# A change to a kernel

A Trainium2 kernel in Tile. Each change is traced through the code before it is run; then its result is given, and at the end why.

## The inputs

From the reference program:

~~~python
kernel_name = 'mk_recurrent_d2_jaxref_r4_2f8faf'
~~~

The reference program's inputs, by name, type and shape:

~~~text
L0_attn_x: float32 [2, 2048, 256]
L0_attn_qkv_w: float32 [256, 768]
L0_attn_qkv_b: float32 [768]
L0_attn_rq_w: float32 [256, 64]
L0_attn_rq_b: float32 [64]
L0_attn_rkv_w: float32 [256, 128]
L0_attn_rkv_b: float32 [128]
L0_attn_rout_w: float32 [64, 256]
L0_attn_rout_b: float32 [256]
L0_attn_out_w: float32 [256, 256]
L0_attn_out_b: float32 [256]
L0_attn_gl_w: float32 [16, 1]
L0_attn_gr_w: float32 [16, 1]
L0_ffn_Wr: float32 [8, 256]
L0_ffn_W1: float32 [8, 256, 1024]
L0_ffn_b1: float32 [8, 1024]
L0_ffn_Wo: float32 [1024, 256]
L0_ffn_bo: float32 [256]
L0_ffn_gamma: float32 [256]
L0_ffn_beta: float32 [256]
L1_attn_ln1_g: float32 [256]
L1_attn_ln1_b: float32 [256]
L1_attn_w_qkv: float32 [256, 768]
L1_attn_b_qkv: float32 [768]
L1_attn_w_out: float32 [256, 256]
L1_attn_b_out: float32 [256]
L1_attn_ln2_g: float32 [256]
L1_attn_ln2_b: float32 [256]
L1_attn_w1: float32 [256, 1024]
L1_attn_b1: float32 [1024]
L1_attn_w2: float32 [1024, 256]
L1_attn_b2: float32 [256]
L1_ffn_wqkv: float32 [2, 256, 1536]
L1_ffn_q_scale: float32 [2, 64]
L1_ffn_k_scale: float32 [2, 64]
L1_ffn_wo: float32 [2, 512, 256]
L1_ffn_ln_g: float32 [2, 256]
L1_ffn_ln_b: float32 [2, 256]
L1_ffn_w1: float32 [2, 256, 1364]
L1_ffn_b1: float32 [2, 1364]
L1_ffn_w2: float32 [2, 682, 256]
L1_ffn_b2: float32 [2, 256]
~~~

## The kernel

This version passes the check below. Parts that the changes do not touch are left out, as marked.

~~~python
from contextlib import ExitStack
import concourse.bass as bass
import concourse.tile as tile
from concourse import mybir
from concourse._compat import with_exitstack
F32 = mybir.dt.float32
AF = mybir.ActivationFunctionType
ALU = mybir.AluOpType
AX = mybir.AxisListType
P = 128
B, S, D = 2, 2048, 256
NT = B * S // P
TPB = S // P
GT = 4
GW = GT * P
NG = NT // GT
GPB = NG // B
E, FF = 8, 1024
I32 = mybir.dt.int32
FT = NT + E - 1
DH, INNER, HID = 64, 512, 682
HC = 6
BIG = 1e30
CAP = 1e29
@with_exitstack
def kernel_body(ctx: ExitStack, tc: tile.TileContext, io: dict, col: dict):
    nc = tc.nc
    ordered = {e.engine for e in (nc.tensor, nc.vector, nc.scalar, nc.gpsimd)}
    PS = bass.MemoryType.PSUM
    def sb(pool, shape, tag, bufs=None):
        kw = {} if bufs is None else {"bufs": bufs}
        return pool.tile(list(shape), F32, name=tag, tag=tag, **kw)
    const = ctx.enter_context(tc.tile_pool(name="const", bufs=1, side="left"))
    ps = ctx.enter_context(tc.tile_pool(name="ps", bufs=2, space=PS))
    def bank(tag):
        return ps.tile([P, 512], F32, name=tag, tag=tag, bufs=4 if tag == "s" else 2)
# ... lines 37 to 44 left out
    def cc(name, i=0, p=P):
        return cols[0:p, col[name] + i : col[name] + i + 1]
    rmem = ctx.enter_context(tc.tile_pool(name="rmem", bufs=1, space=bass.MemoryType.DRAM))
    rows_r, rows_s = (
        rmem.tile([B * S, D], F32, name=n).rearrange("(n p) d -> p n d", p=P) for n in ("rows_r", "rows_s")
    )
    ysort = rmem.tile([FT * P, D], F32, name="ysort")
    ati = const.tile([P, NT], I32, name="ati", tag="ati")
    def copy(i, out, in_):
        if i % 2:
            nc.scalar.copy(out, in_)
        else:
            nc.vector.tensor_copy(out, in_)
    def bc(ap, axis, shape):
        return ap.unsqueeze(axis).to_broadcast(list(shape))
    def ln_moments(pool, mv, i, pieces):
        st = sb(pool, [P, 2, 6], "ln_st", 2)
        for j, piece in enumerate(pieces):
            nc.vector.bn_stats(st[:, j, :], piece)
        nc.vector.bn_aggr(mv[:, i, :], st[:, 0 : len(pieces), :].rearrange("p a b -> p (a b)"))
    def ln_rsqrt(rs, mv, eps):
        n = mv.shape[1]
        nc.gpsimd.tensor_scalar(rs, mv[:, :, 1], eps, 1.0, ALU.add, ALU.mult)
        nc.gpsimd.tensor_tensor(rs, rs, nhalf[:, 0:n], ALU.pow)
    def normalize(out, in_, mv, rs, i):
        nc.vector.tensor_scalar(out, in_, mv[:, i, 0:1], rs[:, i : i + 1], ALU.subtract, ALU.mult)
    def in_turn(*lanes):
        order = []
        for i, (a, b, lane) in enumerate(lanes):
            total, at = sum(w for w, _ in lane), 0.0
            for w, do in lane:
                order.append((a + (b - a) * (at + w / 2) / total, i, len(order), do))
                at += w
        for _, _, _, do in sorted(order, key=lambda x: x[:3]):
            do()
    def soften(pr, sc, mask, mn):
        nc.vector.tensor_tensor_reduce(pr, sc, mask, 1.0, CAP, ALU.add, ALU.min, mn)
# ... lines 82 to 126 left out
    def collect16(pts, strips, acc, blk, nk, vs):
        for k in range(nk):
            for v in range(2):
                for pt, s in zip(pts, strips):
                    nc.tensor.matmul(
                        acc[v][32 * s : 32 * s + 32, blk, :],
                        lhsT=vs[k][64 * v : 64 * v + 64, 32 * s : 32 * s + 32],
                        rhs=pt[64 * v : 64 * v + 64, k, :],
                        start=(k == 0),
                        stop=(k == nk - 1),
                    )
    def sums():
        return [bank("acc").rearrange("p (b q) -> p b q", q=P) for _ in range(2)]
    def sums_out(pool, acc):
        aT = sb(pool, [P, 2, 2, P], "aT", 2)
        for v in range(2):
            copy(v, aT[:, v, :, :], acc[v][:, 0:2, :])
        return aT
# ... lines 145 to 159 left out
    def project_q(hT, w, q, bq, c):
        mm = bank("s")
        for k in range(2):
            nc.tensor.matmul(mm, lhsT=w[:, k, c * P : (c + 1) * P], rhs=hT[:, k, :], start=(k == 0), stop=(k == 1))
        m3 = mm.rearrange("p (b q) -> p b q", q=64)
        be, bo = bq
        nc.scalar.activation(q[:, c, :, 0, :], m3, AF.Identity, bias=be[:, c : c + 1], scale=cc("even"))
        nc.vector.tensor_scalar(q[:, c, :, 1, :], m3, cc("odd"), bo[:, c : c + 1], ALU.mult, ALU.add)
    def project_k(hT, w, kT, bk, c):
        mm = bank("s")
        for k in range(2):
            nc.tensor.matmul(
                mm, lhsT=w[:, k, D + c * P : D + (c + 1) * P], rhs=hT[:, k, :], start=(k == 0), stop=(k == 1)
            )
        if c:
            nc.scalar.activation(kT[:, c, P:], mm, AF.Identity, bias=cc(bk, c))
        else:
            nc.vector.tensor_scalar(kT[:, c, P:], mm, cc(bk, c), None, ALU.add)
    def project_v(pool, hT, w, bv, t):
# ... lines 179 to 192 left out
    def masked_biases(pool, name):
        be = sb(pool, [P, 2], "bqe", 1)
        bo = sb(pool, [P, 2], "bqo", 1)
        b = cols[:, col[name] : col[name] + 2]
        nc.vector.tensor_scalar(be, b, cc("even"), None, ALU.mult)
        nc.vector.tensor_scalar(bo, b, cc("odd"), None, ALU.mult)
        return be, bo
    def turned_out(pool, o):
        tp = bank("tp")
        for b in range(2):
            nc.tensor.transpose(tp[:, b * P : (b + 1) * P], o[:, b, :], ident)
        oT = sb(pool, [P, 2, 2, 64], "oT")
        nc.scalar.copy(oT.rearrange("p e b q -> p b e q"), tp[:, 0 : 2 * P].rearrange("p (b e q) -> p b e q", b=2, e=2))
        return oT
    def times_out(oT, w):
        mm = bank("s")[:, 0:D]
        for e in range(2):
            nc.tensor.matmul(
                mm, lhsT=oT[:, e, :, :].rearrange("p b q -> p (b q)"), rhs=w[:, e, :], start=(e == 0), stop=(e == 1)
            )
        return mm
    def load_halves(pool, name):
        n = io[name].shape[-1]
        t = sb(pool, [P, n], name, 1)
        for h in range(2):
            nc.sync.dma_start(t[64 * h : 64 * h + 64, :], io[name][h : h + 1, :].to_broadcast([64, n]))
        return t
    def load_rows(pool, name):
        t = sb(pool, [P, io[name].shape[-1]], name, 1)
        nc.sync.dma_start(t, io[name].to_broadcast([P, io[name].shape[-1]]))
        return t
    xin = io["L0_attn_x"].rearrange("b (n p) d -> p (b n) d", p=P)
    with ExitStack() as l0_ctx, tc.manual_schedule(engines=ordered):
        def pool(name, bufs, side, ctx=l0_ctx):
            return ctx.enter_context(tc.tile_pool(name=name, bufs=bufs, side=side))
        dram = l0_ctx.enter_context(tc.tile_pool(name="dram", bufs=1, space=bass.MemoryType.DRAM))
# ... lines 229 to 231 left out
        exi = l0.tile([P, FT], I32, name="exi", tag="exi")
        xsort = dram.tile([FT * P, D], F32, name="xsort")
# ... lines 234 to 259 left out
        before = cst_a[:, 520:648]
# ... lines 261 to 273 left out
        nc.vector.tensor_scalar(brq[:, 0:1], cc("a_brq", p=64), cc("even", p=64), None, ALU.mult)
        nc.vector.tensor_scalar(brq[:, 1:2], cc("a_brq", p=64), cc("odd", p=64), None, ALU.mult)
        def prep(g):
            d = {}
# ... lines 278 to 280 left out
            def moments(t):
                if not t:
                    d["mv"] = sb(xp, [P, GT, 2], "ln_mv", 3)
                    d["rs"] = sb(xp, [P, GT], "ln_rs", 3)
                ln_moments(xp, d["mv"], t, [xg[:, t, :]])
            def turn(c):
                tp = bank("tp")
                for t in range(GT):
                    nc.tensor.transpose(tp[:, t * P : (t + 1) * P], xg[:, t, c * P : (c + 1) * P], ident)
                copy(c, xT[:, c, :], tp)
# ... lines 291 to 315 left out
            def two(shape, tag):
                return [sb(xp, shape, f"{tag}{i}") for i in range(2)]
            def ranks():
                ones = sb(xp, [P, P], "ones")
                nc.vector.memset(ones, 1.0)
                d["rank"] = sb(xp, [P, NT, E], "rank")
                d["total"] = sb(xp, [P, NT, E], "total")
                for name, m in (("rank", before), ("total", ones)):
                    mm = bank("s")[:, 0 : NT * E]
                    nc.tensor.matmul(mm, lhsT=m, rhs=flat, start=True, stop=True)
                    nc.vector.tensor_copy(d[name].rearrange("p t e -> p (t e)"), mm)
# ... lines 327 to 355 left out
            def places_of():
                row = d["row"]
                nc.vector.tensor_tensor(row, d["upto"], d["total"], ALU.subtract)
                nc.vector.tensor_tensor(row, row, d["rank"], ALU.add)
                nc.vector.tensor_tensor(row, row, bc(d["first"], 1, [P, NT, E]), ALU.add)
                nc.vector.tensor_tensor(row, row, oh, ALU.mult)
                at = sb(xp, [P, NT], "at")
                nc.vector.tensor_reduce(at, row, AX.X, ALU.add)
                nc.vector.tensor_copy(ati, at)
            def experts_of():
                past = sb(xp, [P, FT, E], "past")
                nc.vector.tensor_tensor(past, bc(places, 2, [P, FT, E]), bc(d["end"], 1, [P, FT, E]), ALU.is_ge)
                ex = sb(xp, [P, FT], "ex")
                nc.vector.tensor_reduce(ex, past, AX.X, ALU.add)
                nc.vector.tensor_scalar(ex, ex, float(E - 1), None, ALU.min)
                nc.vector.tensor_copy(exi, ex)
            return [(1, ranks), (1, running), (1, ends), (1, places_of), (1, experts_of)]
        def send(t):
            nc.gpsimd.indirect_dma_start(
                xsort, bass.IndirectOffsetOnAxis(ap=ati[:, t : t + 1], axis=0), xn[:, t, :], None
            )
        pm = []
        sorted_tiles = {}
        def open_experts():
            x_ctx.close()
            pm.append(pool("pm", 1, "right"))
        def expert_load(i):
            e = nc.sync.value_load(exi[0:1, i : i + 1], min_val=0, max_val=E - 1)
            d = sorted_tiles[i] = {}
            d["w"] = sb(pm[0], [P, 2 * FF + FF // P], "w1", 3)
            nc.sync.dma_start(d["w"], io["W1b"][bass.ds(e, 1), :, :].rearrange("o p n -> p (o n)"))
            d["xs"] = sb(pm[0], [P, D], "xs", 3)
            nc.sync.dma_start(d["xs"], xsort[i * P : (i + 1) * P, :])
        def expert(i):
# ... lines 390 to 421 left out
            def second(half):
                if not half:
                    d["mm"] = bank("s")
                mm, n = d["mm"], FF // P // 2
# ... lines 426 to 436 left out
            def end():
                y = d["y"]
                normalize(y, y, d["mv"], d["rs"], 0)
                nc.gpsimd.tensor_tensor(y, y, gamma, ALU.mult)
                nc.gpsimd.tensor_tensor(y, y, beta, ALU.add)
                nc.sync.dma_start(ysort[i * P : (i + 1) * P, :], y)
# ... lines 443 to 459 left out
        def head(g):
            d = groups[g] = {}
            gi = g % GPB
            nl = 16 * gi
            xT = xTa[:, :, g * GW : (g + 1) * GW]
            def begin():
                d["q"] = sb(pa, [P, 2, 2 * GT, 2, 64], "q")
                d["kT"] = sb(pa, [P, 2, P + GW], "kT")
                d["rq"] = sb(pa, [64, 2 * GT, 2, 64], "rq")
                d["pooled"] = sb(pa, [P, 2, 64], "pooled")
                d["rk"] = sb(pa, [64, 64], "rk")
                d["rv"] = sb(pa, [P, 32], "rv")
                if gi:
                    nc.gpsimd.tensor_copy(d["kT"][:, :, 0:P], groups[g - 1]["kT"][:, :, GW:])
                    nc.gpsimd.tensor_copy(d["pooled"], groups[g - 1]["pooled"])
                    nc.gpsimd.tensor_copy(d["rk"], groups[g - 1]["rk"])
                else:
                    nc.gpsimd.memset(d["pooled"], 0.0)
                    nc.gpsimd.memset(d["rk"], 0.0)
            def pool_tokens():
                nc.vector.tensor_reduce(
                    d["pooled"][:, :, nl : nl + 16], xT.rearrange("p k (l w) -> p k l w", w=32), AX.X, ALU.add
                )
            def latent_queries():
                mm = bank("s")
                for k in range(2):
                    nc.tensor.matmul(mm[0:64, :], lhsT=rqw[:, k, :], rhs=xT[:, k, :], start=(k == 0), stop=(k == 1))
                m3 = mm[0:64, :].rearrange("p (b q) -> p b q", q=64)
                rq = d["rq"]
                nc.scalar.activation(rq[:, :, 0, :], m3, AF.Identity, bias=brq[:, 0:1], scale=cc("even", p=64))
                nc.vector.tensor_scalar(rq[:, :, 1, :], m3, cc("odd", p=64), brq[:, 1:2], ALU.mult, ALU.add)
            def latent_keys():
                mm = bank("s")
                pooled = d["pooled"]
                for k in range(2):
                    nc.tensor.matmul(
                        mm[0:64, 0:16],
                        lhsT=rkvw[:, k, 0:64],
                        rhs=pooled[:, k, nl : nl + 16],
                        start=(k == 0),
                        stop=(k == 1),
                    )
                nc.scalar.activation(
                    d["rk"][:, nl : nl + 16], mm[0:64, 0:16], AF.Identity, bias=cc("a_brk", p=64), scale=1.0 / 32
                )
                mm = bank("s")
                for v in range(2):
                    for k in range(2):
                        nc.tensor.matmul(
                            mm[64 * v : 64 * v + 64, 0:32],
                            lhsT=pooled[:, k, :],
                            rhs=rkvw[:, k, 64 + 32 * v : 96 + 32 * v],
                            start=(k == 0),
                            stop=(k == 1),
                        )
                nc.vector.scalar_tensor_tensor(d["rv"], mm[:, 0:32], 1.0 / 32, brv, ALU.mult, ALU.add)
            lane = [(0.5, begin), (0.5, pool_tokens)]
            lane += [(1, lambda c=c: project_q(xT, wqkv, d["q"], (bqe, bqo), c)) for c in range(2)]
            lane += [(1, lambda c=c: project_k(xT, wqkv, d["kT"], "a_bk", c)) for c in range(2)]
            return lane + [(1, latent_queries), (1, latent_keys)]
        def project_values(n):
            g, t = n // GT, n % GT
            values[n] = project_v(pa, xTa[:, :, g * GW : (g + 1) * GW], wqkv, bv, t)
# ... lines 523 to 549 left out
        def scale_latent(n):
            pr, zl = scores["latent", n]
            nc.vector.tensor_scalar(zl, zl, 1e-30, None, ALU.max)
            nc.vector.reciprocal(zl, zl)
            nc.vector.tensor_tensor(pr, pr, bc(zl, 3, [P, 2, 2, 64]), ALU.mult)
        def turn_latent(n):
            pr, _ = scores.pop(("latent", n))
            tp = bank("tp")
            for blk in range(2):
                nc.tensor.transpose(
                    tp[:, blk * P : (blk + 1) * P], pr[:, blk, :, :].rearrange("p v j -> p (v j)"), ident
                )
            pt = turns["latent", n] = sb(pa, [P, 2, P], "ptl", 2)
            nc.scalar.copy(pt.rearrange("p k q -> p (k q)"), tp[:, 0 : 2 * P])
# ... lines 564 to 574 left out
        def split(i):
            n, j = divmod(i, 4)
            return n, j // 2, ((0, 1), (2, 3))[j % 2], min(3, 2 * (n % TPB) + j // 2 + 1)
        def score(i):
            n, blk, strips, nk = split(i)
            if i % 4 == 0:
                zss[n] = sb(pa, [P, 2, 2, 4], "zs", 3)
            d = groups[n // GT]
            scores[i] = weigh16(pa, d["q"], d["kT"], 2 * (n % GT) + blk, nk, mask_a[blk], strips, zss[n], blk)
        def turn(i):
            turns[i] = turned(pa, scores.pop(i))
        def total(i):
            n, blk, strips, nk = split(i)
            keys = [(m, h) for m in (n - 1, n) for h in range(2)][blk : blk + 3][3 - nk :]
            collect16(turns.pop(i), strips, accs[n], blk, nk, [values[m][:, h, :] for m, h in keys])
        def latent_out(n):
            d = outs[n] = {}
            def take():
                d["latT"] = sb(pa, [64, 2, P], "latT")
                for v in range(2):
                    copy(v, d["latT"][32 * v : 32 * v + 32], accs[n][v][32 * v : 32 * v + 32, 2:4, :])
# ... lines 596 to 616 left out
            return take, spread
        def finish(n):
            d = outs[n]
            def take():
                acc = accs.pop(n)
                d["aT"] = sums_out(pa, acc)
                zs = zss[n]
                nc.vector.tensor_scalar(zs, zs, 1e-30, None, ALU.max)
                nc.vector.reciprocal(zs, zs)
            def divide():
                d["o"] = divided(pa, d["aT"], zss.pop(n))
            lo = lambda: d["o"].rearrange("p b v s d -> p (b v s) d")
            def weigh():
                d["g1"] = sb(pa, [P, 16, 16], "g1")
                nc.gpsimd.tensor_tensor(d["g1"], lo(), bc(gl, 1, [P, 16, 16]), ALU.mult)
                nc.gpsimd.tensor_tensor(d["g1"], d["g1"], d["g2"], ALU.add)
                nc.gpsimd.tensor_tensor(lo(), lo(), d["rem"], ALU.subtract)
            def gate():
                d["gate"] = sb(pa, [P, 16], "gate")
                nc.vector.tensor_reduce(d["gate"], d["g1"], AX.X, ALU.add)
                nc.scalar.activation(d["gate"], d["gate"], AF.Exp, scale=-1.0)
            def mix():
                nc.vector.tensor_scalar(d["gate"], d["gate"], 1.0, None, ALU.add)
                nc.vector.reciprocal(d["gate"], d["gate"])
                nc.vector.tensor_tensor(lo(), lo(), bc(d["gate"], 2, [P, 16, 16]), ALU.mult)
                nc.gpsimd.tensor_tensor(lo(), lo(), d["rem"], ALU.add)
            def back():
                d["oT"] = turned_out(pa, d["o"].rearrange("p b v s d -> p b (v s d)"))
            def out():
                s = sb(pa, [P, D], "s")
                nc.vector.tensor_tensor(s, times_out(d["oT"], outw), bout, ALU.add)
                nc.sync.dma_start(rows_s[:, n, :], s)
                del outs[n]
            return [take, divide, weigh, gate, mix, back, out]
        def attention(g):
            lane = []
            none = lambda: None
            for n in range(GT * g, GT * (g + 1)):
                take, divide, weigh, gate, mix, back, out = finish(n - 1) if n else [none] * 7
                take_latent, spread = latent_out(n)
                ahead = [none] * 4
                if n + 1 < NT:
                    ahead = [lambda f=f, n=n: f(n + 1) for f in (weigh_latent, scale_latent, turn_latent, project_values)]
                among = [
                    [[take], [divide, lambda n=n: total_latent(n)], [weigh]],
                    [[take_latent], [gate], []],
                    [[mix, spread], [ahead[0]], [back]],
                    [[ahead[3], ahead[1]], [out], [ahead[2]]],
                ]
                for j in range(4):
                    i = 4 * n + j
                    lane += [(1, lambda i=i: turn(i))] + [(0.3, f) for f in among[j][0]]
                    if i + 1 < 4 * NT:
                        lane.append((1, lambda i=i: score(i + 1)))
                    lane += [(0.3, f) for f in among[j][1]] + [(1, lambda i=i: total(i))]
                    lane += [(0.3, f) for f in among[j][2]]
            return lane
        in_turn((0, 1, prep(0)), (0.5, 1.5, prep(1)), (0.9, 1.8, head(0)))
        project_values(0)
        weigh_latent(0)
        score(0)
        scale_latent(0)
        turn_latent(0)
# ... lines 680 to 683 left out
        for g in range(NG):
            lanes = [(0, 1, attention(g))]
            if g < NG - 1:
                lanes.append((0.05, 0.75, head(g + 1)))
            if g == 0:
                lanes += [(0.3 * k, 0.3 * k + 0.35, prep(2 + k)) for k in range(3)]
            if g == 1:
                lanes += [(0.16 * k, 0.16 * k + 0.25, prep(5 + k)) for k in range(3)]
                lanes += [(0.6, 0.68, route()), (0.7, 1, sends[0:11])]
            if g == 2:
                lanes.append((0, 0.56, sends[11:]))
                lanes.append((0.57, 0.62, [(1, open_experts)] + [(1, lambda i=i: expert_load(i)) for i in range(2)]))
            share, due = [], weight * shares[g]
            while flow and (due > 0 or g == NG - 1):
                due -= flow[0][0]
                share.append(flow.pop(0))
            if share:
                lanes.append((1 - shares[g] if g == 2 else 0, shares[g] if g == NG - 1 else 1, share))
            in_turn(*lanes)
        for step in finish(NT - 1):
            step()
    wd = ctx.enter_context(tc.tile_pool(name="wd", bufs=1, side="left"))
    gres = ctx.enter_context(tc.tile_pool(name="gres", bufs=1, side="right"))
    G = sb(gres, [P, NT, D], "G")
    with tc.tile_pool(name="pd", bufs=2, side="left") as pd, tc.manual_schedule(engines=ordered):
        NR, NM = 2 * NG, 2 * NT
        wqkv, wo, w1, w2 = {}, {}, {}, {}
        def load_wqkv(l):
            wqkv[l] = sb(wd, [P, 2, 3 * INNER], "d_wqkv")
            nc.sync.dma_start(wqkv[l], io["L1_ffn_wqkv"][l].rearrange("(k p) n -> p k n", p=P))
        def load_wo(l):
            wo[l] = sb(wd, [P, INNER // P, D], "d_wo")
            nc.sync.dma_start(wo[l], io["d_wo"][l].rearrange("(k p) n -> p k n", p=P))
        def load_w12(l):
            w1[l] = sb(wd, [P, 2, 2, HC * P], "d_w1")
            nc.sync.dma_start(
                w1[l].rearrange("p k a n -> p k (a n)"), io["d_w1"][l].rearrange("(k p) n -> p k n", p=P)
            )
            w2[l] = sb(wd, [P, HC, D], "d_w2")
            nc.sync.dma_start(w2[l], io["d_w2"][l].rearrange("(k p) n -> p k n", p=P))
# ... lines 724 to 737 left out
        def head64(u):
            return slice(64 * u, 64 * u + 64)
# ... lines 740 to 782 left out
        def group(r):
            return slice((r % NG) * GT, (r % NG) * GT + GT)
        def shifted_rows(what, r):
            if (what, r) not in shifted:
                xs = shifted[what, r] = sb(pd, [P, GT, P], what)
                if r % GPB == 0:
                    nc.gpsimd.memset(xs[0:1, 0, :], 0.0)
            return shifted[what, r]
        def shift(what, r, x, t0=0, nt=GT):
            xs, h = shifted_rows(what, r), x[:, :, P:D]
            b = t0 + nt
            c = min(b, GT - 1)
            nc.sync.dma_start(xs[1:113, t0:b, :], h[0:112, t0:b, :])
            nc.sync.dma_start(xs[113:128, t0:b, :], h[112:127, t0:b, :])
            if t0 < c:
                nc.sync.dma_start(xs[0:1, t0 + 1 : c + 1, :], h[127:128, t0:c, :])
            if b == GT and r % GPB < GPB - 1:
                nc.sync.dma_start(shifted_rows(what, r + 1)[0:1, 0, :], h[127:128, GT - 1, :])
        def head(r):
            x = G[:, group(r), :]
            lane = []
            if r < NG:
                d = {}
                def fetch():
                    d["mv"] = sb(pd, [P, GT, 2], "h_mv", 2)
                    d["rs"] = sb(pd, [P, GT], "h_rs", 2)
                    nc.sync.dma_start(x, xin[:, group(r), :])
                    d["sg"] = sb(pd, [P, GT, D], "sg", 1)
                    nc.sync.dma_start(d["sg"], rows_s[:, group(r), :])
                    d["yg"] = sb(pd, [P, GT, D], "yg", 1)
                def gather(t):
                    n = r * GT + t
                    nc.gpsimd.indirect_dma_start(
                        d["yg"][:, t, :], None, ysort, bass.IndirectOffsetOnAxis(ap=ati[:, n : n + 1], axis=0)
                    )
                def residual(t):
                    nc.gpsimd.tensor_tensor(d["sg"][:, t, :], d["sg"][:, t, :], d["yg"][:, t, :], ALU.mult)
                    nc.vector.tensor_tensor(x[:, t, :], x[:, t, :], d["sg"][:, t, :], ALU.add)
                    ln_moments(pd, d["mv"], t, [x[:, t, :]])
                lane.append((0.1, fetch))
                lane += [(0.3, lambda t=t: gather(t)) for t in range(GT)]
                lane.append((3, lambda: None))
                lane.append((1, lambda: nc.scalar.activation(d["yg"], d["yg"], AF.Silu)))
                lane += [(1, lambda t=t: residual(t)) for t in range(GT)]
                lane.append((0.1, lambda: nc.sync.dma_start(rows_r[:, group(r), :], x)))
                lane.append((1, lambda: ln_rsqrt(d["rs"], d["mv"], 1e-5)))
                lane.append((2, lambda: None))
                for t in range(GT):
                    lane.append((1, lambda t=t: normalize(x[:, t, :], x[:, t, :], d["mv"], d["rs"], t)))
            lane.append((0.1, lambda: shift("xs_a", r, x)))
            def turn(c):
                if r not in heads:
                    heads[r] = sb(pd, [P, 2, GW], "hT")
                tp = bank("tp")
                for t in range(GT):
                    nc.tensor.transpose(
                        tp[:, t * P : (t + 1) * P], shifted["xs_a", r][:, t, :] if c else x[:, t, 0:P], ident
                    )
                copy(c, heads[r][:, c, :], tp)
            return lane + [(1, lambda: turn(0)), (2, lambda: None), (1, lambda: turn(1))]
        def turn_tile(m, j):
            if m < 0 or f"{j}T" in tiles[m]:
                return
            d = tiles[m]
            if j:
                dst = d["1T"] = sb(pd, [P, 4, 2 * P], "kT", 3)
                if m % TPB:
                    nc.gpsimd.tensor_copy(dst[:, :, 0:P], tiles[m - 1]["1T"][:, :, P:])
                dst = dst[:, :, P:]
            else:
                dst = d["0T"] = sb(pd, [P, 4, P], "qT", 3)
            tp = bank("tp")
            for c in range(4):
                nc.tensor.transpose(
                    tp[:, c * P : (c + 1) * P],
                    d["sq"][:, j, 2 * c : 2 * c + 2, :].rearrange("p h d -> p (h d)"),
                    ident,
                )
            copy(j, dst, tp.rearrange("p (c q) -> p c q", c=4))
        def prepare(m):
            l, r, t = m // NT, m // GT, m % GT
            d = tiles[m] = {}
            def begin():
                d["tab"] = tab = sb(pd, [P, 4, 2, 32], "tab")
                nc.gpsimd.tensor_tensor(tab, bc(base[:, m % TPB, :, :], 2, [P, 4, 2, 32]), rw[:, l], ALU.mult)
                d["qk"] = sb(pd, [P, 2, 8, DH], "scr", 5)
            def project(j):
                mm = bank("s")
                for k in range(2):
                    nc.tensor.matmul(
                        mm,
                        lhsT=heads[r][:, k, t * P : (t + 1) * P],
                        rhs=wqkv[l][:, k, j * INNER : (j + 1) * INNER],
                        start=(k == 0),
                        stop=(k == 1),
                    )
                copy(j + 1, d["qk"][:, j, :, :], mm.rearrange("p (h d) -> p h d", h=8))
            def values():
                v = d["v"] = sb(pd, [P, 2, 4, DH + 1], "v", 4)
                nc.gpsimd.memset(v[:, :, :, DH : DH + 1], 1.0)
                mm = bank("s").rearrange("p (b n) -> p b n", b=2)
                for b in range(2):
                    for k in range(2):
                        for w in range(2):
                            nc.tensor.matmul(
                                mm[64 * w : 64 * w + 64, b, :],
                                lhsT=heads[r][:, k, t * P + 64 * b : t * P + 64 * b + 64],
                                rhs=wqkv[l][:, k, 2 * INNER + 256 * w : 2 * INNER + 256 * w + 256],
                                start=(k == 0),
                                stop=(k == 1),
                            )
                nc.scalar.copy(v[:, :, :, 0:DH], mm.rearrange("p b (h d) -> p b h d", h=4))
            def square():
                d["sq"] = sb(pd, [P, 2, 8, DH], "scr", 5)
                nc.scalar.activation(d["sq"], d["qk"], AF.Square)
            def cross(hf):
                if not hf:
                    d["r2"] = sb(pd, [P, 2, 8, DH], "scr", 5)
                nc.gpsimd.tensor_tensor(
                    d["r2"][:, :, :, 32 * hf : 32 * hf + 32],
                    d["qk"][:, :, :, 32 - 32 * hf : 64 - 32 * hf],
                    bc(d["tab"][:, 2:4, hf, :], 2, [P, 2, 8, 32]),
                    ALU.mult,
                )
            def lengths():
                inv = d["inv"] = sb(pd, [P, 2, 8], "inv")
                nc.vector.tensor_reduce(inv, d["sq"], AX.X, ALU.add)
                nc.vector.tensor_scalar(inv, inv, 1e-24, None, ALU.max)
                nc.gpsimd.tensor_tensor(
                    inv.rearrange("p a h -> p (a h)"), inv.rearrange("p a h -> p (a h)"), nhalf, ALU.pow
                )
            def straight():
                nc.vector.tensor_tensor(
                    d["sq"],
                    d["qk"],
                    bc(d["tab"][:, 0:2, :, :].rearrange("p a h d -> p a (h d)"), 2, [P, 2, 8, DH]),
                    ALU.mult,
                )
            def join():
                nc.vector.tensor_tensor(d["sq"], d["sq"], d["r2"], ALU.add)
            def scale():
                nc.vector.tensor_tensor(d["sq"], d["sq"], bc(d["inv"], 3, [P, 2, 8, DH]), ALU.mult)
            return [
                (0.5, begin),
                (2, lambda: project(0)),
                (2, lambda: project(1)),
                (1, lambda: turn_tile(m - 1, 0)),
                (1, square),
                (1, lambda: turn_tile(m - 1, 1)),
                (1, lambda: cross(0)),
                (1, lengths),
                (2, values),
                (1, lambda: cross(1)),
                (1, straight),
                (1, join),
                (1, scale),
            ]
        def score(i):
            n, blk = i // 2, i % 2
            scores[i] = weigh64(tiles[n]["0T"], tiles[n]["1T"], blk, min(3, i % (2 * TPB) + 1))
        def turn_weights(i):
            turns[i] = turned(pd, scores.pop(i))
        def sum_block(i):
            n, blk = i // 2, i % 2
            if not blk:
                accs[n] = [
                    bank("acc")[:, 0 : 4 * (DH + 1)].rearrange("p (b u d) -> p b u d", b=2, u=2) for _ in range(2)
                ]
            keys = [(m, b) for m in (n - 1, n) for b in range(2)][blk : blk + 3][3 - min(3, i % (2 * TPB) + 1) :]
            collect64(turns.pop(i), accs[n], blk, [tiles[m]["v"][:, b, :, :] for m, b in keys])
        def divide(n):
            acc = accs.pop(n)
            rz = sb(pd, [P, 2, 2, 2], "rz")
            for w in range(2):
                nc.vector.tensor_copy(rz[:, w, :, :], acc[w][:, :, :, DH])
            nc.vector.reciprocal(rz, rz)
            o = outs[n] = sb(pd, [P, 2, 2, 2, DH], "o")
            for w in range(2):
                nc.vector.tensor_tensor(
                    o[:, :, :, w, :], acc[w][:, :, :, 0:DH], bc(rz[:, w, :, :], 3, [P, 2, 2, DH]), ALU.mult
                )
        def turn_out(n):
            o = outs[n]
            tp = bank("tp")
            for u in range(2):
                for b in range(2):
                    i = 2 * u + b
                    nc.tensor.transpose(
                        tp[:, i * P : (i + 1) * P], o[:, b, u, :, :].rearrange("p w d -> p (w d)"), ident
                    )
            oT = outs[n] = sb(pd, [P, 2, 2, 2, 64], "oT")
            for u in range(2):
                copy(
                    u,
                    oT[:, u, :, :, :].rearrange("p e b q -> p b e q"),
                    tp[:, u * 256 : (u + 1) * 256].rearrange("p (b e q) -> p b e q", b=2, e=2),
                )
        def project_tile(n):
            r, t = n // GT, n % GT
            oT = outs.pop(n)
            mm = bank("s")
            for c in range(4):
                nc.tensor.matmul(
                    mm[:, 0:D],
                    lhsT=oT[:, c // 2, c % 2, :, :].rearrange("p b q -> p (b q)"),
                    rhs=wo[n // NT][:, c, :],
                    start=(c == 0),
                    stop=(c == 3),
                )
            if r not in x1s:
                x1s[r] = sb(pd, [P, GT, D], "x1")
            nc.vector.tensor_tensor(x1s[r][:, t, :], mm[:, 0:D], G[:, n % NT, :], ALU.add)
            if n == NT - 1:
                load_wo(1)
        def finish(n):
            return [(0.5, lambda: divide(n)), (0.5, lambda: turn_out(n)), (1, lambda: project_tile(n))]
        def attention(r):
            lane = []
            for i in range(2 * GT * r, 2 * GT * (r + 1)):
                done = finish(i // 2 - 1) if i % 2 == 0 and i else []
                lane.append((1, lambda i=i: turn_weights(i)))
                lane += done[0:1]
                if i + 1 < 2 * NM:
                    lane.append((1, lambda i=i: score(i + 1)))
                lane += done[1:2]
                lane.append((1, lambda i=i: sum_block(i)))
                lane += done[2:3]
            return lane
        def forward(r, t0=0, nt=GT):
            d = {}
            l, g = r // NG, r % NG
            ts, w = range(t0, t0 + nt), nt * P
            def begin():
                d["x1"] = x1s[r]
                shift("xs_b", r, d["x1"], t0, nt)
                d["mv"] = sb(pd, [P, GT, 2], "f_mv", 2)
                d["rs"] = sb(pd, [P, GT], "f_rs", 2)
                d["h2"] = sb(pd, [P, GT, P], "h2", 1)
                d["h2T"] = sb(pd, [P, 2, GW], "h2T", 1)
            def moments(t):
                ln_moments(pd, d["mv"], t, [d["x1"][:, t, 0:P], shifted["xs_b", r][:, t, :]])
            def norm(t):
                xs = shifted["xs_b", r]
                normalize(d["h2"][:, t, :], d["x1"][:, t, 0:P], d["mv"], d["rs"], t)
                normalize(xs[:, t, :], xs[:, t, :], d["mv"], d["rs"], t)
            def turn(c):
                tp = bank("tp")
                for i, t in enumerate(ts):
                    nc.tensor.transpose(
                        tp[:, i * P : (i + 1) * P], shifted["xs_b", r][:, t, :] if c else d["h2"][:, t, :], ident
                    )
                out = d["h2T"][:, c, 0:w]
                if c:
                    nc.scalar.activation(out, tp[:, 0:w], AF.Identity, bias=cc(f"d_lb{l}", c), scale=cc(f"d_lg{l}", c))
                else:
                    nc.vector.tensor_scalar(out, tp[:, 0:w], cc(f"d_lg{l}", c), cc(f"d_lb{l}", c), ALU.mult, ALU.add)
            def widen(cs):
                if "u" not in d:
                    d["u"] = sb(pd, [P, HC, GW], "u", 1)
                for c in cs:
                    ga = []
                    for a in (1, 0):
                        mm = bank("s")[:, 0:w]
                        for k in range(2):
                            nc.tensor.matmul(
                                mm,
                                lhsT=w1[l][:, k, a, c * P : (c + 1) * P],
                                rhs=d["h2T"][:, k, 0:w],
                                start=(k == 0),
                                stop=(k == 1),
                            )
                        ga.append(mm)
                    ge = sb(pd, [P, GW], "ge")[:, 0:w]
                    nc.scalar.activation(ge, ga[0], AF.Gelu, bias=cc(f"d_b1g{l}", c))
                    nc.vector.scalar_tensor_tensor(
                        d["u"][:, c, 0:w], ga[1], cc(f"d_b1a{l}", c), ge, ALU.add, ALU.mult
                    )
            def narrow(t):
                x1, i = d["x1"][:, t, :], t - t0
                nc.gpsimd.tensor_tensor(x1, x1, rows[:, l, 0:D], ALU.add)
                mm = bank("s")
                for c in range(HC):
                    nc.tensor.matmul(
                        mm[:, 0:D],
                        lhsT=d["u"][:, c, i * P : (i + 1) * P],
                        rhs=w2[l][:, c, :],
                        start=(c == 0),
                        stop=(c == HC - 1),
                    )
                nc.vector.tensor_tensor(G[:, g * GT + t, :], mm[:, 0:D], x1, ALU.add)
            lane = [(0.1, begin), (3, lambda: None)]
            lane += [(0.7, lambda t=t: moments(t)) for t in ts]
            lane += [(1, lambda: ln_rsqrt(d["rs"][:, t0 : t0 + nt], d["mv"][:, t0 : t0 + nt, :], 1e-5))]
            lane += [(0.5, lambda: None)]
            lane += [(0.7, lambda t=t: norm(t)) for t in ts]
            lane += [(0.7, lambda c=c: turn(c)) for c in range(2)] + [(0.5, lambda: None)]
            lane += [(5, lambda: widen(range(0, 3))), (5, lambda: widen(range(3, 6)))]
            lane += [(2.5, lambda t=t: narrow(t)) for t in ts]
            if l:
                gg = G[:, g * GT + t0 : g * GT + t0 + nt, :]
                lane.append((0.5, lambda: nc.scalar.activation(gg, gg, AF.Silu)))
            if r == NG - 1:
                lane.append((0, lambda: load_w12(1)))
            return lane
        begin, *rest = head(0)
        begin[1]()
        load_rest()
        in_turn((0, 1, rest))
        in_turn((0, 1, prepare(0)), (0.8, 1.8, prepare(1)))
        score(0)
        for r in range(NR):
            lanes = [(0, 1, attention(r))]
            ahead = [prepare(m) for m in range(GT * r + 2, min(GT * r + GT + 2, NM))]
            if r == NG - 1:
                ahead.insert(2, [(0, lambda: load_wqkv(1)), (8, lambda: None)])
            if r == NR - 1:
                ahead.append([(1, lambda j=j: turn_tile(NM - 1, j)) for j in range(2)])
            lanes.append((0, 1 if r < NR - 1 else 0.5, sum(ahead, [])))
            if r < NR - 1:
                lanes.append((0, 0.45, head(r + 1)))
            if r:
                lanes.append((0.17, 1 if r < NR - 1 else 0.66, forward(r - 1)))
            if r == NR - 1:
                lanes.append((0.7, 1, forward(r, 0, 2)))
            in_turn(*lanes)
        in_turn((0, 0.5, finish(NM - 1)), (0, 1, forward(NR - 1, 2, 1)))
        in_turn((0, 1, forward(NR - 1, 3, 1)))
    cw_qkv = sb(wd, [P, 2, 3 * D], "d_wqkv")
    nc.sync.dma_start(cw_qkv, io["L1_attn_w_qkv"].rearrange("(k p) n -> p k n", p=P))
    cw_out = sb(wd, [P, 2, D], "d_wo")
    nc.sync.dma_start(cw_out, io["c_out_w"].rearrange("(k p) n -> p k n", p=P))
    w1 = sb(wd, [P, 2, 4 * D], "d_w1")
    nc.sync.dma_start(w1, io["L1_attn_w1"].rearrange("(k p) n -> p k n", p=P))
    w2 = sb(wd, [P, 8, D], "d_w2")
    nc.sync.dma_start(w2, io["L1_attn_w2"].rearrange("(k p) n -> p k n", p=P))
    with tc.tile_pool(name="pc", bufs=2, side="left") as pc, tc.manual_schedule(engines=ordered):
        rows = load_rows(pc, "rows_c")
        bout, b2 = rows[:, 0:256], rows[:, 256:512]
        bv = load_halves(pc, "halves_c")
        bq = masked_biases(pc, "c_bq")
        zero_v = sb(pc, [P, 2, P], "zero_v", 1)
        nc.vector.memset(zero_v, 0.0)
        yout = io["out"].rearrange("b (n p) d -> p (b n) d", p=P)
        groups, values, zss, accs, scores, turns, outs = {}, {}, {}, {}, {}, {}, {}
        def head(g):
            d = groups[g] = {}
            gi = g % GPB
            def fetch():
                d["rg"] = sb(pc, [P, GT, D], "rg", 3)
                nc.sync.dma_start(d["rg"], rows_r[:, g * GT : (g + 1) * GT, :])
                d["mv"] = sb(pc, [P, GT, 2], "h_mv")
                d["rs"] = sb(pc, [P, GT], "h_rs")
                d["r2"] = sb(pc, [P, GT], "h_r2")
            def scales():
                v, rs, r2 = d["mv"][:, :, 1], d["rs"], d["r2"]
                ln_rsqrt(rs, d["mv"], 1e-5)
                nc.gpsimd.tensor_tensor(r2, rs, rs, ALU.mult)
                nc.gpsimd.tensor_tensor(r2, r2, v, ALU.mult)
                nc.gpsimd.tensor_scalar(r2, r2, 1e-5, 1.0, ALU.add, ALU.mult)
                nc.gpsimd.tensor_tensor(r2, r2, nhalf[:, 0:GT], ALU.pow)
                nc.gpsimd.tensor_tensor(r2, r2, rs, ALU.mult)
            def norm(t):
                if not t:
                    d["x"] = sb(pc, [P, GT, D], "xn")
                    d["h"] = sb(pc, [P, GT, D], "h", 1)
                normalize(d["x"][:, t, :], d["rg"][:, t, :], d["mv"], d["rs"], t)
                normalize(d["h"][:, t, :], d["rg"][:, t, :], d["mv"], d["r2"], t)
                nc.gpsimd.tensor_tensor(d["x"][:, t, :], d["x"][:, t, :], bout, ALU.add)
            def turn(c):
                if not c:
                    d["hT"] = sb(pc, [P, 2, GW], "hT")
                tp = bank("tp")
                for t in range(GT):
                    nc.tensor.transpose(tp[:, t * P : (t + 1) * P], d["h"][:, t, c * P : (c + 1) * P], ident)
                affine(d["hT"][:, c, :], tp, c, "c_ln1_g", "c_ln1_b")
            def keys(c):
                if not c:
                    d["kT"] = sb(pc, [P, 2, P + GW], "kT")
                    if gi:
                        nc.gpsimd.tensor_copy(d["kT"][:, :, 64:P], groups[g - 1]["kT"][:, :, GW + 64 :])
                    else:
                        nc.gpsimd.memset(d["kT"][:, :, 64:P], 0.0)
                project_k(d["hT"], cw_qkv, d["kT"], "c_bk", c)
            def queries(c):
                if not c:
                    d["q"] = sb(pc, [P, 2, 2 * GT, 2, 64], "q")
                project_q(d["hT"], cw_qkv, d["q"], bq, c)
            lane = [(0.1, fetch), (3, lambda: None)]
            lane += [(0.7, lambda t=t: ln_moments(pc, d["mv"], t, [d["rg"][:, t, :]])) for t in range(GT)]
            lane += [(1, scales), (3, lambda: None)]
            lane += [(1, lambda t=t: norm(t)) for t in range(GT)] + [(0.5, lambda: None)]
            lane += [(1, lambda c=c: turn(c)) for c in range(2)] + [(0.5, lambda: None)]
            lane += [(2, lambda c=c: keys(c)) for c in range(2)]
            return lane + [(2, lambda c=c: queries(c)) for c in range(2)]
        def affine(out, tp, c, scale, shift):
            if c:
                nc.scalar.activation(out, tp, AF.Identity, bias=cc(shift, c), scale=cc(scale, c))
            else:
                nc.vector.tensor_scalar(out, tp, cc(scale, c), cc(shift, c), ALU.mult, ALU.add)
        def project_values(n):
            values[n] = project_v(pc, groups[n // GT]["hT"], cw_qkv, bv, n % GT)
        def score(i):
            n, strips = i // 2, ((0, 1), (2, 3))[i % 2]
            if i % 2 == 0:
                zss[n] = sb(pc, [P, 2, 2, 4], "zs", 3)
            g, zs = groups[n // GT], zss[n]
            banks = [bank("s").rearrange("p (b v n) -> p b v n", b=2, v=2) for _ in strips]
            for blk in range(2):
                bi = 2 * (n % GT) + blk
                for v in range(2):
                    for sc, st in zip(banks, strips):
                        h = slice(32 * st, 32 * st + 32)
                        nc.tensor.matmul(
                            sc[:, blk, v, :],
                            lhsT=g["q"][h, v, bi, :, :].rearrange("p e q -> p (e q)"),
                            rhs=g["kT"][h, v, 64 + 64 * bi : 192 + 64 * bi],
                            start=True,
                            stop=True,
                        )
            scores[i] = []
            for sc, st in zip(banks, strips):
                pr = sb(pc, [P, 4, 2, 64], "pr", 4)
                mn = sb(pc, [P, 2, 2], "mn", 6)
                parts = [(blk, v, pr[:, 2 * blk : 2 * blk + 2, v, :]) for blk in range(2) for v in range(2)]
                for blk, v, w in parts:
                    soften(
                        w,
                        sc[:, blk, v, :].rearrange("p (k j) -> p k j", j=64),
                        mask_c.rearrange("p (k j) -> p k j", j=64),
                        mn[:, blk, v : v + 1],
                    )
                for blk, v, w in parts:
                    nc.scalar.activation(
                        w, w, AF.Exp, bias=mn[:, blk, v : v + 1], scale=-1.0, accum_out=zs[:, v, blk, st : st + 1]
                    )
                scores[i].append(pr)
        def total(i):
            n, strips = i // 2, ((0, 1), (2, 3))[i % 2]
            if i % 2 == 0:
                accs[n] = sums()
            acc, pts = accs[n], turns.pop(i)
            before_v = values[n - 1] if n % TPB else zero_v
            vs = [(before_v, 1), (values[n], 0), (values[n], 1)]
            for blk in range(2):
                for k in range(2):
                    vt, h = vs[blk + k]
                    for v in range(2):
                        for pt, st in zip(pts, strips):
                            nc.tensor.matmul(
                                acc[v][32 * st : 32 * st + 32, blk, :],
                                lhsT=vt[64 * v : 64 * v + 64, h, 32 * st : 32 * st + 32],
                                rhs=pt[64 * v : 64 * v + 64, 2 * blk + k, :],
                                start=(k == 0),
                                stop=(k == 1),
                            )
        def finish(n):
            d = {}
            g, t = n // GT, n % GT
            def take():
                nc.vector.reciprocal(zss[n], zss[n])
                d["aT"] = sums_out(pc, accs.pop(n))
            def divide():
                d["o"] = divided(pc, d["aT"], zss.pop(n))
            def back():
                d["oT"] = turned_out(pc, d["o"].rearrange("p b v s d -> p b (v s d)"))
            def out():
                if not t:
                    groups[g]["y"] = sb(pc, [P, GT, D], "y")
                nc.vector.tensor_tensor(
                    groups[g]["y"][:, t, :], times_out(d["oT"], cw_out), groups[g]["x"][:, t, :], ALU.add
                )
            return [take, divide, back, out]
        def attention(g):
            lane = []
            none = lambda: None
            for n in range(GT * g, GT * (g + 1)):
                take, divide, back, out = finish(n - 1) if n else [none] * 4
                ahead = (lambda n=n: project_values(n + 1)) if n + 1 < NT else none
                for i, among in ((2 * n, (take, divide, back)), (2 * n + 1, (out, ahead, none))):
                    def turn(i=i):
                        turns[i] = turned(pc, scores.pop(i))
                    lane += [(2, turn), (0.3, among[0])]
                    if i + 1 < 2 * NT:
                        lane.append((2, lambda i=i: score(i + 1)))
                    lane += [(0.3, among[1]), (2, lambda i=i: total(i)), (0.3, among[2])]
            return lane
        def forward(g, t0=0, nt=GT):
            d = {}
            ts = range(t0, t0 + nt)
            w = nt * P
            def moments(t):
                if t == t0:
                    d["mv"] = sb(pc, [P, GT, 2], "f_mv")
                    d["rs"] = sb(pc, [P, GT], "f_rs")
                ln_moments(pc, d["mv"], t, [groups[g]["y"][:, t, :]])
            def norm(t):
                if t == t0:
                    d["h2"] = sb(pc, [P, GT, D], "h2", 1)
                y = groups[g]["y"][:, t, :]
                normalize(d["h2"][:, t, :], y, d["mv"], d["rs"], t)
                nc.gpsimd.tensor_tensor(y, y, b2, ALU.add)
            def turn(c):
                if not c:
                    d["h2T"] = sb(pc, [P, 2, GW], "h2T", 1)
                tp = bank("tp")
                for i, t in enumerate(ts):
                    nc.tensor.transpose(tp[:, i * P : (i + 1) * P], d["h2"][:, t, c * P : (c + 1) * P], ident)
                affine(d["h2T"][:, c, 0:w], tp[:, 0:w], c, "c_ln2_g", "c_ln2_b")
            def widen(cs):
                if not cs[0]:
                    d["m"] = sb(pc, [P, 8, GW], "m1", 1)
                for c in cs:
                    mm = bank("s")[:, 0:w]
                    for k in range(2):
                        nc.tensor.matmul(
                            mm,
                            lhsT=w1[:, k, c * P : (c + 1) * P],
                            rhs=d["h2T"][:, k, 0:w],
                            start=(k == 0),
                            stop=(k == 1),
                        )
                    nc.scalar.activation(d["m"][:, c, 0:w], mm, AF.Gelu, bias=cc("c_b1", c))
            def narrow(t):
                mm = bank("s")[:, 0:D]
                i = t - t0
                for c in range(8):
                    nc.tensor.matmul(
                        mm, lhsT=d["m"][:, c, i * P : (i + 1) * P], rhs=w2[:, c, :], start=(c == 0), stop=(c == 7)
                    )
                out = groups[g]["y"][:, t, :]
                nc.vector.tensor_tensor(out, mm, out, ALU.add)
                nc.gpsimd.tensor_tensor(out, out, G[:, g * GT + t, :], ALU.mult)
                nc.gpsimd.tensor_tensor(out, out, groups[g]["rg"][:, t, :], ALU.add)
                nc.sync.dma_start(yout[:, g * GT + t, :], out)
            lane = [(0.7, lambda t=t: moments(t)) for t in ts]
            lane += [(0.5, lambda: ln_rsqrt(d["rs"][:, t0 : t0 + nt], d["mv"][:, t0 : t0 + nt, :], 1e-5))]
            lane += [(1, lambda: None)]
            lane += [(0.7, lambda t=t: norm(t)) for t in ts] + [(0.3, lambda: None)]
            lane += [(0.7, lambda c=c: turn(c)) for c in range(2)] + [(0.7, lambda: None)]
            lane += [(3.4, lambda c=c: widen((c, c + 1))) for c in range(0, 8, 2)]
            return lane + [(3.4, lambda t=t: narrow(t)) for t in ts]
        in_turn((0, 1, head(0)))
        project_values(0)
        score(0)
        for g in range(NG):
            lanes = [(0, 1, attention(g))]
            if g < NG - 1:
                lanes.append((0.17, 0.9, head(g + 1)))
            if g:
                lanes.append((0.2, 1 if g < NG - 1 else 0.68, forward(g - 1)))
            if g == NG - 1:
                lanes.append((0.73, 1, forward(g, 0, 2)))
            in_turn(*lanes)
        in_turn((0, 0.6, [(1, step) for step in finish(NT - 1)]), (0, 1, forward(NG - 1, 2, 1)))
        in_turn((0, 1, forward(NG - 1, 3, 1)))
def _constants():
    import numpy as np
# ... lines 1340 to 1362 left out
_DIRECT = [
# ... lines 1364 to 1367 left out
def _layout(a):
# ... lines 1369 to 1383 left out
    def add(name, v):
        v = np.asarray(v, np.float32).reshape(-1)
        n = -(-v.size // P)
        c = np.zeros(n * P, np.float32)
        c[: v.size] = v
        col[name] = sum(p.shape[1] for p in parts)
        parts.append(c.reshape(n, P).T)
    odd = (np.arange(P) % 32) // 16
    add("even", np.where(odd == 0, -0.25, 0.0))
    add("odd", np.where(odd == 1, -0.25, 0.0))
    add("a_bq", a["L0_attn_qkv_b"][:D])
    add("a_bk", a["L0_attn_qkv_b"][D : 2 * D])
# ... lines 1396 to 1407 left out
    def row(*vs):
        return np.concatenate([np.asarray(v).reshape(-1) for v in vs])[None, :]
    def even_odd(m):
        return m.reshape(2, 4, 2, 16, -1).transpose(2, 0, 1, 3, 4).reshape(2, P, -1)
# ... lines 1412 to 1434 left out
def kernel(**inputs):
# ... lines 1436 to 1440 left out
    io = {
        n: nc.dram_tensor(f"in_{n}_dram", v.shape, mybir.dt.from_np(v.dtype), kind="ExternalInput").ap()
        for n, v in arrays.items()
    }
    io["out"] = nc.dram_tensor("out_dram", (B, S, D), F32, kind="ExternalOutput").ap()
# ... lines 1446 to 1450 left out
~~~

## The check

Each version is built for the chip and then run in the instruction-level simulator with its race detector on. The run must end, and the outputs must be finite and agree with the reference within bounds. A version can fail by a data race, a semaphore race, a deadlock, NaN or inf, wrong values, a read of memory that it has not written, or a refusal by the build. The simulator fills memory that was never written with NaN and refuses most reads of bytes that still belong to an earlier tile. Tile gives a tile its slot at its first write; tiles of one tag take their slots in the order in which the code first writes them, while other ready work may be reordered; a deadlock over slots is found when the kernel is built.

## Change 1, to the kernel above

~~~diff
--- before.py
+++ after.py
@@ -999,14 +999,18 @@
         def attention(r):
             lane = []
             for i in range(2 * GT * r, 2 * GT * (r + 1)):
-                done = finish(i // 2 - 1) if i % 2 == 0 and i else []
-                lane.append((1, lambda i=i: turn_weights(i)))
-                lane += done[0:1]
-                if i + 1 < 2 * NM:
-                    lane.append((1, lambda i=i: score(i + 1)))
-                lane += done[1:2]
-                lane.append((1, lambda i=i: sum_block(i)))
-                lane += done[2:3]
+                n, odd = i // 2 - 1, i % 2
+                def small(i=i, n=n, odd=odd):
+                    if n >= 0 and not odd:
+                        divide(n)
+                    if i + 1 < 2 * NM:
+                        score(i + 1)
+                    sum_block(i)
+                lane += [(1, lambda i=i: turn_weights(i)), (1, lambda: None), (1.5, small)]
+                if n >= 0:
+                    lane.append((1, lambda n=n: project_tile(n)) if odd else (0.5, lambda n=n: None))
+                    if not odd:
+                        lane.append((0.5, lambda n=n: turn_out(n)))
             return lane
         def forward(r, t0=0, nt=GT):
             d = {}
@@ -1101,9 +1105,9 @@
             if r < NR - 1:
                 lanes.append((0, 0.45, head(r + 1)))
             if r:
-                lanes.append((0.17, 1 if r < NR - 1 else 0.66, forward(r - 1)))
+                lanes.append((0.25, 1 if r < NR - 1 else 0.74, forward(r - 1)))
             if r == NR - 1:
-                lanes.append((0.7, 1, forward(r, 0, 2)))
+                lanes.append((0.76, 1, forward(r, 0, 2)))
             in_turn(*lanes)
         in_turn((0, 0.5, finish(NM - 1)), (0, 1, forward(NR - 1, 2, 1)))
         in_turn((0, 1, forward(NR - 1, 3, 1)))
~~~

### Trace

1. The diff, hunk by hunk.
 - `attention(r)` in the `pd` section: `divide(n)`, `score(i + 1)` and `sum_block(i)` become one step, `small`. `turn_out(n)` moves to after `sum_block(i)` on even i. `project_tile(n)` moves from i = 2n+2 to i = 2n+3. Empty steps change the lane weights. Touched: PSUM tags `acc`, `s`, `tp`; SBUF tags `o`, `oT`, `rz`, `x1`; the order against tags `qT`, `kT`, `v`.
 - `forward(r - 1)` starts at 0.25 in place of 0.17, and ends at 0.74 in place of 0.66 in the last round.
 - `forward(r, 0, 2)` starts at 0.76 in place of 0.7.

2. Coverage. NT = 32, NM = 64, NG = 8, NR = 16, so i runs 0..127.
 - i = 0 and 1: n = -1, so nothing of `finish` runs.
 - i = 2: n = 0, `divide(0)`, then `turn_out(0)`. i = 3: 3 // 2 - 1 = 0, `project_tile(0)`.
 - i = 64, 65: n = 31 on both.
 - i = 126, 127: n = 62 on both. n = 63 remains for `finish(NM - 1)` after the loop.
 Each n gets each of the three steps once, in order. The closures bind `i`, `n`, `odd` by default arguments, and the conditional selects between whole tuples.

3. PSUM `acc`, two slots. `accs[n]` takes both banks at `sum_block(2n)`. Can round n+1 write before n is read? At i = 2n+2 `small` calls `divide(n)` first, which reads both banks through `reciprocal` and the two `tensor_tensor` calls, and then `sum_block(2n+2)`. Tile orders the PE write behind those reads. VectorE's divide waits for `sum_block(2n+1)`, already ahead on the PE queue, and that one needs only weights turned and `v` tiles written earlier. There is no cycle. The bodies of `collect64`, `weigh64` and `turned` are not printed, but their call order is still turn(i), score(i+1), sum(i).

4. Does some lane now slip between steps so that `s` or `tp` is held? `project_tile` takes `s` and evacuates it inside the same step; `turn_out` does so with `tp`. `widen` takes two of four `s` banks and reads both within its loop body. No held `s` or `tp` bank crosses a step in the printed code of the `pd` section.

5. `outs[n]` is `o` from divide to turn_out, both at i = 2n+2, and `oT` until i = 2n+3. The next `divide(n+1)` comes at i = 2n+4. Both tags have two slots, and at most one is live.

6. Lane weights. Each i carries 1 + 1 + 1.5 = 3.5, plus 1 when n >= 0 (0.5 + 0.5 on even, 1 on odd). For r >= 1 the total is 8 × 4.5 = 36; for r = 0 it is 34.

7. Does `forward(r - 1)` read an `x1` tile not yet written? The last tile of group r-1 is n = 4r-1, projected at i = 8r+1. Its midpoint is 4.5 + 3.5 + 0.5 = 8.5, and 8.5/36 = 0.236. The forward lane's `begin` sits just above 0.25, so `shift("xs_b", ...)` and the moments are emitted after the write. At the old start of 0.17 this would have failed; the second hunk closes it. In the last round the 0.25 start gives the same answer.

8. Last round, `forward(15, 0, 2)`: it needs n = 60 and 61. `project_tile(61)` is at i = 125, the sixth of the round: 22.5 + 3.5 + 0.5 = 26.5, and 26.5/36 = 0.736, below 0.76. `shift` with t0=0, nt=2 reads `h[..., 0:2]` only, since c = 2. `forward(15, 2, 1)` needs n = 62, projected at i = 127 inside the loop. `forward(15, 3, 1)` runs after `finish(63)` has been emitted.

9. One-slot tags `h2`, `h2T`, `u`: is a new tile written while an old reader comes later? In the last round forward(14) ends below 0.74 and forward(15, 0, 2) starts above 0.76. Elsewhere the forwards lie in separate `in_turn` calls.
 `x1` has two slots. `x1s[r]` is first written by `project_tile(4r)` at i = 8r+3; its slot's earlier owner is `x1s[r-2]`, whose forward ran in round r-1.
 `xs_b` of r+1 is first written in forward(r)'s begin, after forward(r-1) is wholly emitted.

10. Are `qT`/`kT` ready for the shifted `score`? `prepare` weighs 15.5, with `turn_tile(m - 1, 1)` at midpoint 7. Over four prepares it falls at 0.113 + 0.25q. `score(8r+2+2q)` is called in `small` of i = 8r+1+2q, midpoint 4.5 + 2 + 0.75 = 7.25, thus 0.201 + 0.25q.
 Round 0: 6.25/34 = 0.184, then 0.419, 0.684, 0.949, against 0.113, 0.363, 0.613, 0.863. Ordered.
 Round 7, with weight 8 inserted (total 70): turns at 0.100, 0.321, 0.657, 0.879 against 0.201, 0.451, 0.701, 0.951. Ordered.
 Round 15: total 33 over half the span, turns at 0.106 and 0.341, and the appended tile 63 at 0.49. Ordered against 0.201, 0.451 and 0.701.

11. Slots of `v` (four): does prepare's `memset` need a slot whose reader is emitted later? v of m = 4r+2+q replaces v of m-4, last read by `sum_block(8r-1+2q)`. For q = 0 that is in the previous round. For q = 1 it is i = 8r+1 at 0.201 (0.184 in round 0), against values at 0.25 + 0.169 = 0.419. Round 7: 0.371, 0.707, 0.929 against 0.201, 0.451, 0.701. Round 15: 0.394 against 0.201. No cycle.
 `kT` and `qT` (three slots): the tile replaced in quarter q is 4r-2+q, last scored at i = 8r-4+2q, at least three blocks earlier. Its copy into the next kT is older too.

12. G. `project_tile(n)` reads `G[:, n % NT, :]` later than before. Does `narrow` overwrite it first? `narrow` comes after `begin`, so after the 0.236 point. In round 15 `narrow(0)` and `narrow(1)` touch G[28], G[29], read at or before 0.736. G[30] is rewritten only after the loop. `head(r+1)` with r+1 >= 8 reads a group finished seven rounds earlier.

13. Weights. `load_wo(1)` now runs at i = 65, behind `project_tile(31)`'s matmuls on `wo[0]`. `project_tile(32)` follows at i = 67 with `wo[1]`. `load_w12(1)` still closes forward(7) in round 8, ahead of forward(8) in round 9. No pool gains a tile, so space is unchanged, and no operand takes a new form.

14. Weighing: no fault is met on any traced path. The riskiest new access is the `shift` and moments read of tile 3 of `x1s[r-1]`, with a margin of only 0.236 against 0.25; `lanes.append((0.25, ...forward(r - 1)))` closes it. The second is 0.736 against 0.76, closed by `(0.76, 1, forward(r, 0, 2))`. The arithmetic per tile is the same, so the values should stay. The forecast is a pass.

Verdict before the run: it passes the check (chance of passing: 94 in 100).

### Result

The version passed the check.

## Why change 1 passed

A near version read memory that it had not written, or went out of bounds:

~~~text
RuntimeError: Attempt to read data for sbuf tensor x1_12500 (id: 1795) accessed memory that's potentially conflicting with
  - w1_10780 (line 32, id: 1547)
~~~

From that version to this one:

~~~diff
--- before.py
+++ after.py
@@ -1106,7 +1106,7 @@
                 lanes.append((0, 0.45, head(r + 1)))
             if r:
-                lanes.append((0.17, 1 if r < NR - 1 else 0.66, forward(r - 1)))
+                lanes.append((0.25, 1 if r < NR - 1 else 0.74, forward(r - 1)))
             if r == NR - 1:
-                lanes.append((0.7, 1, forward(r, 0, 2)))
+                lanes.append((0.76, 1, forward(r, 0, 2)))
             in_turn(*lanes)
         in_turn((0, 0.5, finish(NM - 1)), (0, 1, forward(NR - 1, 2, 1)))
~~~

The easiest place to break is the hand-over of `x1` from `attention(r)` to `forward(r - 1)`. Change 1 moves `project_tile(n)` to i = 2n + 3, so the last tile of a group, n = 4r - 1, is written at i = 8r + 1. Its midpoint is 8.5 of 36, or 0.236 of the round. In the kernel before the change it was at i = 8r, at 4.5 of 32, or 0.141, which the start of 0.17 covered.

`begin` of `forward` calls `shift("xs_b", r, d["x1"], t0, nt)`, which reads all four tiles. Tile orders accesses as the code writes them, so a read written before its producer gets no wait on it. The line `lanes.append((0.25, ...forward(r - 1)))` puts the read after 0.236.

The near version differs only in the two starts and in the last-round end of `forward(r - 1)`, 0.66 in place of 0.74. With 0.17, round 1 reads tile 3 of `x1s[0]` before `project_tile(3)` has written it. Those bytes still belong to `w1`, the expert weights of `pm`, as the message says of `x1_12500` and `w1_10780`. The message names no instruction; `shift` is the likely first reader.

The start of 0.76 likewise covers `project_tile(61)` at 26.5 of 36, or 0.736. With 0.7 that read would also come early (not run separately). The rule comes from the stated check and the message.

On a chip. No chip run of this version is shown, and a pass in the simulator leaves that open.

The trace in hindsight. The forecast was right. Step 7 decided it, with 0.236 against 0.25, and it foretold the failure at 0.17; step 8 set 0.736 against 0.76, without saying what the start of 0.7 would do. Both recount correctly.

Step 3 is false in "reads both banks through `reciprocal`": `tensor_copy` reads the banks into `rz`, and `reciprocal` works on `rz`. Step 9 is false in "xs_b of r+1 is first written in forward(r)'s begin" for r = 3, 7 and 11, where `r % GPB < GPB - 1` fails and the tile is made in its own forward. Step 11's "(0.184 in round 0)" has no predecessor: m = 3 replaces no tile. Step 12's "seven rounds earlier" is six: `head(r+1)` runs in round r, `forward(r-7)` in round r-6.

Steps 3 and 4 touch unprinted `collect64`, `weigh64` and `turned`; the pass shows no fault there in simulation.

To carry over. When a change delays a producer in one weighted lane of `in_turn`, recompute the midpoint of its last write, with the new lane total, against the start of every lane whose first step reads that tile, including a first step such as `shift` that reads the whole group.
